# A change to a kernel

A Trainium2 kernel in raw Bass. Each change is traced through the code before it is run; then its result is given, and at the end why.

## The inputs

From the reference program:

~~~python
kernel_name = 'mk_xattn_ffn_d1_seqx_r4_fa3e8d'
~~~

The reference program's inputs, by name, type and shape:

~~~text
x: float32 [8, 256, 512]
fside_S2_0: float32 [256]
ctx_2048: float32 [8, 256, 512]
L0_xattn_k: float32 [32, 512]
L0_ffn_gate_w: float32 [8, 512]
L0_ffn_shared_wg: float32 [704, 512]
L0_ffn_shared_wu: float32 [704, 512]
L0_ffn_shared_wd: float32 [512, 704]
L0_ffn_exp_wg: float32 [8, 352, 512]
L0_ffn_exp_wu: float32 [8, 352, 512]
L0_ffn_exp_wd: float32 [8, 512, 352]
~~~

## The kernel

This version passes the check below. Parts that the changes do not touch are left out, as marked.

~~~python
from contextlib import ExitStack
import concourse.bass as bass
from concourse import mybir
ALU = mybir.AluOpType
ACT = mybir.ActivationFunctionType
AX_X = mybir.AxisListType.X
F32 = mybir.dt.float32
F16 = mybir.dt.float16
I32 = mybir.dt.int32
U32 = mybir.dt.uint32
P = 128
B, S, L = 8, 256, 512
NH = 8
H = S // NH
LB = L // P
HG = 8
G = H // HG
RG = HG * NH
TG = B * RG
Q = TG // P
T = B * S
COLS = B * NH * NH
E = 8
# ... lines 24 to 28 left out
SH_GU = LB * 2 * SFF
SH_W = SH_GU + SM * L
SH_PIECE = 1024
SH_PIECES = -(-SH_W // SH_PIECE)
EX_W = 2 * LB * FF + FK * L
EX_PARTS = 4
EX_PIECE = EX_W // EX_PARTS
# ... lines 36 to 40 left out
ROUTE_SCALE = 2.5
WS = 256.0
# ... lines 43 to 51 stand in the diff
    pair_rows = nc.dram_tensor("pair_rows", [TROWS, L], F32).ap()
    table = nc.dram_tensor("pair_table", [TROWS, 2], I32).ap()
    with ExitStack() as stack:
        def sb(name, shape, dt):
            return stack.enter_context(nc.sbuf_tensor(name, shape, dt))
        def sem(name):
            return stack.enter_context(nc.semaphore(name))
        ps = stack.enter_context(nc.psum_tensor("banks", [P, 8, 512], F32))
        arena = sb("arena", [P, E * EX_W], F32)
        place = [0]
        def carve(words):
# ... lines 63 to 79 stand in the diff
        gu_h, gu_l = shared_gu[:, 0:SH_GU // 2].bitcast(F16), shared_gu[:, SH_GU // 2:SH_GU].bitcast(F16)
        d_n = SH_W - SH_GU
        d_h, d_l = shared_d[:, 0:d_n // 2].bitcast(F16), shared_d[:, d_n // 2:d_n].bitcast(F16)
        experts = arena[:, :].bitcast(F16)
        x_tok = [sb(f"x_tok{i}", [P, Q, L], F32) for i in range(2)] + [x_tok2]
        normed = sb("normed", [P, Q, L], F32)
        mixT = sb("mixT", [P, LB * TG], F32)
        xfh = sb("xfh", [P, LB, TG], F16)
        xfl = sb("xfl", [P, LB, TG], F16)
# ... lines 89 to 91 left out
        hTh = sb("hTh", [P, SM, TG], F16)
        hTl = sb("hTl", [P, SM, TG], F16)
        stages = sb("stages", [P, 2 * EX_PIECE], F32)
        stage = [stages[:, 0:EX_PIECE], stages[:, EX_PIECE:2 * EX_PIECE],
                 x_tok[1].rearrange("p q l -> p (q l)")[:, 0:EX_PIECE], mixT[:, 0:EX_PIECE]]
        early = [e * EX_W + EX_W for e in range(3)]
        def raw_piece(e, c):
            if isinstance(e, int) and 1 <= e <= 2:
                return arena[:, early[e] + c * EX_PIECE:early[e] + (c + 1) * EX_PIECE]
            return stage[c]
        kept = [stages[:, 0:Q * L].rearrange("p (q l) -> p q l", q=Q)] * 2 + [ctx_tok, normed]
        con = sb("con", [P, CONST_W], F32)
        ident, block8, before, ones = (con[:, i * P:(i + 1) * P] for i in range(4))
# ... lines 105 to 112 left out
        gate_raw = sb("gate_raw", [P, LB * E], F32)
        gate_h = sb("gate_h", [P, LB * E], F16)
        gate_l = sb("gate_l", [P, LB * E], F16)
# ... lines 116 to 125 left out
        picked = sb("picked", [P, Q + 1, E], F16)
        masks16 = sb("masks16", [P, 2 * P], F16)
# ... lines 128 to 141 left out
        past, past_n = (mixT[0:1, EX_PIECE + i * SLOTS * E:EX_PIECE + (i + 1) * SLOTS * E]
                        .rearrange("p (t e) -> p t e", e=E) for i in range(2))
        t_start = mixT[0:1, EX_PIECE + 2 * SLOTS * E:EX_PIECE + 2 * SLOTS * E + SLOTS]
# ... lines 145 to 157 left out
        small_in = sem("small_in")
        x_in = [sem(f"x_in{g}") for g in range(G)]
# ... lines 160 to 168 stand in the diff
        base_stored = sem("base_stored")
        rows_kept = sem("rows_kept")
        rows_sent = sem("rows_sent")
        pads_sent = sem("pads_sent")
        pairs_stored = sem("pairs_stored")
        ids_in = [sem(f"ids_in{i}") for i in range(RING)]
# ... lines 175 to 184 stand in the diff
        v_ready = sem("v_ready")
        skip_ready = sem("skip_ready")
# ... lines 187 to 232 left out
        bank = [ps[:, i, :] for i in range(8)]
        GATE, UP = bank[4], bank[5]
# ... lines 235 to 254 left out
        turn_order += [("out", G - 1), ("rank", G - 2), ("xf", G - 1), ("rank", G - 1)]
        turn_read = [t for name, g in turn_order for t in turns_of(name, g)]
# ... lines 257 to 264 stand in the diff
            return min(SH_PIECE, SH_W - i * SH_PIECE) if isinstance(i, int) else SH_PIECE
        def shared_piece(i, down, gate_up):
            down_pieces = d_n // SH_PIECE
            if isinstance(i, int) and i < down_pieces:
                return down[:, i * SH_PIECE:(i + 1) * SH_PIECE]
            return gate_up[:, bass.ds((i - down_pieces) * SH_PIECE, shared_width(i))]
        def down_bank(g, q):
            return bank[4 + (q if isinstance(g, int) and g == G - 1 else q % 2)]
        def half_tile(m):
            return isinstance(m, int) and m == 0
# ... lines 275 to 277 left out
        pieces_after = [[divmod(i, EX_PARTS) for i in range(2 * EX_PARTS + sum(split_after[:m]),
                                                            2 * EX_PARTS + sum(split_after[:m + 1]))]
                        for m in range(SM)]
# ... lines 281 to 292 stand in the diff
                                 src.rearrange("(q t) r l -> t r q l", t=2)[b2]).then_inc(done, 16)
            def load_context(g):
                sp.wait_ge(skip_done, Q * g)
                load_rows(ctx_tok, ctx_rows[g], ctx_in[g])
            def load_hidden(g):
                sp.dma_start(cT[g % 2], ctx_hidden[g]).then_inc(cT_in[g], 16)
# ... lines 299 to 302 left out
            def load_shared(i, par):
                sp.dma_start(stage[par][:, 0:SH_PIECE], shared_w[:, bass.ds(i * SH_PIECE, SH_PIECE)]
                             ).then_inc(stage_in[par], 16)
            def next_shared(i, par):
                sp.wait_ge(shared_l, i - 1)
                load_shared(i, par)
            def load_piece(e, c):
                done = early_in[e - 1][c] if isinstance(e, int) and 1 <= e <= 2 else stage_in[c]
                sp.dma_start(raw_piece(e, c), expert_w[bass.ds(e, 1), :, c * EX_PIECE:(c + 1) * EX_PIECE]
                             .rearrange("e p n -> (e p) n")).then_inc(done, 16)
            def load_expert(e, *parts):
                before = 0 if isinstance(e, int) and e == 3 else e - 1
# ... lines 315 to 318 left out
            sp.dma_start(con[:], consts).then_inc(const_in, 16)
            sp.dma_start(filt_all, krev).then_inc(filt_all_in, 16)
# ... lines 321 to 333 stand in the diff
            sp.dma_start(table, table0).then_inc(init_done, 16)
            sp.dma_start(pair_rows[E * EROWS:TROWS, :], zeros).then_inc(init_done, 16)
# ... lines 336 to 343 stand in the diff
                    load_context(1)
                elif g < G - 1:
# ... lines 346 to 349 left out
                    sp.wait_ge(mix_done, HG * g)
                    load_hidden(g + 1)
                if g > 0:
                    if g == 1:
                        sp.wait_ge(shared_l, SH_PIECES)
                    elif g == 2:
# ... lines 356 to 370 stand in the diff
            sp.wait_ge(rows_sent, 16 * 2 * Q * 2)
            load_piece(0, 0)
# ... lines 373 to 375 left out
            sp.wait_ge(mix_done, H)
# ... lines 377 to 387 left out
            def load_tile(t, slot):
                r = sp.value_load(tile_row[0:1, bass.ds(t, 1)], min_val=0, max_val=TROWS - P)
                sp.dma_start(xg[slot], pair_rows[bass.ds(r, P), :]).then_inc(rows_in[slot], 16)
                sp.dma_start(ids[slot][:], table[bass.ds(r, P), :]).then_inc(ids_in[slot], 16)
# ... lines 392 to 402 left out
            with sp.Fori(0, TILES // RING - 1) as j:
# ... lines 404 to 409 left out
            sp.wait_ge(base_stored, 32 * G)
            sp.wait_ge(init_done, 48)
# ... lines 412 to 424 stand in the diff
            def place(q, k):
                return bass.IndirectOffsetOnAxis(ap=row[:, q, k:k + 1], axis=0)
# ... lines 427 to 434 left out
            def send_pads():
                for e in range(E):
                    behind = bass.IndirectOffsetOnAxis(ap=pad_row[:, e:e + 1], axis=0)
                    nc.gpsimd.indirect_dma_start(out=pair_rows, out_offset=behind, in_=normed[:, 0, :],
                                                 in_offset=None).then_inc(pads_sent, 16)
            def send_pairs():
                for q in range(Q):
# ... lines 442 to 496 stand in the diff
                    pool.wait_ge(init_done, 48)
                elif g < G - 1:
# ... lines 499 to 505 left out
            def add_tile(t, slot):
                pool.wait_ge(r_y, t + 1)
                if not isinstance(t, int) or t > 0:
# ... lines 509 to 511 left out
                nc.gpsimd.indirect_dma_start(
                    out=out, out_offset=bass.IndirectOffsetOnAxis(ap=ids[slot][:, 0:1], axis=0),
                    in_=yg[slot], in_offset=None, compute_op=ALU.add).then_inc(added, 16)
            add_tile(0, 0)
            with pool.Fori(0, (TILES - 3) // RING) as j:
# ... lines 517 to 521 left out
        def _(pe):
            turn = [0]
            def take():
# ... lines 525 to 528 left out
                return bank[6 + k % 2]
            def split_products(dst, w, x, n, first=0, end=None):
                for k in range(first, end or n):
                    (wh, wl), (xh, xl) = w(k), x(k)
                    nc.tensor.matmul(dst, wh, xh, start=(k == 0), stop=False)
# ... lines 534 to 550 stand in the diff
                    last = nc.tensor.transpose(dst[:, lb * P:(lb + 1) * P], src(lb), ident)
                last.then_inc(done, 1)
# ... lines 553 to 561 left out
            def mix_out(g, tiles=range(Q)):
                pe.wait_ge(mix_done, HG * (g + 1))
                for q in tiles:
                    transpose_tile(take(), lambda lb: mixT[:, lb * TG + q * P:lb * TG + (q + 1) * P], outT_ready)
# ... lines 566 to 569 left out
            def logits(g):
# ... lines 571 to 573 left out
                for q in range(Q):
                    last = split_products(
                        t[:, q * E:(q + 1) * E],
                        lambda lb: (xfh[:, lb, q * P:(q + 1) * P], xfl[:, lb, q * P:(q + 1) * P]),
                        lambda lb: (gate_h[:, lb * E:(lb + 1) * E], gate_l[:, lb * E:(lb + 1) * E]), LB)
                last.then_inc(logit_ready, 1)
            def ranks(g):
# ... lines 581 to 583 left out
                for k in range(Q):
                    last = nc.tensor.matmul(t[:, (k + 1) * E:(Q + 1) * E].rearrange("p (q e) -> p q e", e=E), ones16,
                                            picked[:, k:k + 1, :].to_broadcast([P, Q - k, E]), start=False,
                                            stop=(k == Q - 1))
                last.then_inc(rank_ready, 1)
            def gate_up(g, m, banks=(GATE, UP), ahead=0):
                pe.wait_ge(hm_done, SM * g + m + 1 - ahead)
                if g > 0:
                    pe.wait_ge(base_ready, Q * g)
                for half, dst in enumerate(banks[0:1] if half_tile(m) else banks):
                    def weights(lb):
                        c = bass.ds(lb * 2 * SFF + half * (SFF - HALF) + m * P, P)
                        return gu_h[:, c], gu_l[:, c]
                    last = split_products(dst, weights, lambda lb: (xfh[:, lb, :], xfl[:, lb, :]), LB)
                last.then_inc(gu_ready, 1)
            def down(g, q, first=0, end=SM):
                if q >= 2 and g < G - 1 and first == 0:
                    pe.wait_ge(base_ready, Q * g + q - 1)
                rows = [slice(0, HALF if half_tile(k) else P) for k in range(SM)]
                terms = (down_bank(g, q),
                         lambda k: (hTh[rows[k], k, q * P:(q + 1) * P], hTl[rows[k], k, q * P:(q + 1) * P]),
                         lambda k: (d_h[rows[k], k * L:(k + 1) * L], d_l[rows[k], k * L:(k + 1) * L]), SM)
                if q == 0:
# ... lines 607 to 610 left out
                    last = split_products(*terms, first=SM - 1)
                else:
                    last = split_products(*terms, first=first, end=end)
# ... lines 614 to 616 left out
            prepare(0)
            for q in range(Q):
# ... lines 619 to 656 stand in the diff
                    down(g - 1, 1)
                    prepare(g + 1)
# ... lines 659 to 675 left out
            down(G - 2, 3, first=SM // 2)
            logits(G - 1)
            def weights_of(t):
                return pe.value_load(tile_w[0:1, bass.ds(t, 1)], min_val=0, max_val=(E - 1) * 2 * EX_W)
            def need_of(t):
                return pe.value_load(tile_need[0:1, t:t + 1], min_val=EX_PARTS, max_val=E * EX_PARTS)
            pe.wait_ge(prod_done, LB * H)
            pairs_of_banks = ((GATE, UP), (bank[0], bank[1]))
            gate_up(G - 1, 0)
            gate_up(G - 1, 1, pairs_of_banks[1], 1)
            ranks(G - 1)
            with pe.Fori(0, (SM - 2) // 2) as j:
                for u in range(2):
                    gate_up(G - 1, 2 + 2 * j + u, pairs_of_banks[u], 1)
            def tile_in(t, slot, n):
                pe.wait_ge(rows_in[slot], 16 * n)
                transpose_tile(bank[2], lambda lb: xg[slot][:, lb * P:(lb + 1) * P], r_xT)
# ... lines 693 to 698 left out
            def tile_gate_up(t, par, w):
                pe.wait_ge(r_xl, t + 1)
                for half in range(2):
                    last = split_products(
                        bank[half][:, 0:FF],
                        lambda lb: (xgh[par][:, lb * P:(lb + 1) * P], xgl[par][:, lb * P:(lb + 1) * P]),
                        lambda lb: (experts[:, bass.ds(w + (half * LB + lb) * FF, FF)],
                                    experts[:, bass.ds(w + EX_W + (half * LB + lb) * FF, FF)]), LB)
                last.then_inc(r_gu, 1)
            def tile_hidden(t):
                pe.wait_ge(r_hm, t + 1)
                for k in range(FK):
                    c = min(k * P, FF - P)
                    last = nc.tensor.transpose(bank[3][:, k * P:(k + 1) * P], hm[:, c:c + P], ident)
                last.then_inc(r_hT, 1)
            def tile_down(t, w):
                pe.wait_ge(r_hl, t + 1)
                if not isinstance(t, int) or t > 0:
                    pe.wait_ge(r_y, t)
                last = split_products(
                    bank[4],
                    lambda k: (hgh[:, k * P:(k + 1) * P], hgl[:, k * P:(k + 1) * P]),
                    lambda k: (experts[:, bass.ds(w + 2 * LB * FF + k * L, L)],
                               experts[:, bass.ds(w + EX_W + 2 * LB * FF + k * L, L)]), FK)
# ... lines 723 to 727 left out
            down(G - 1, 3, first=SM // 2)
# ... lines 729 to 742 left out
            with pe.Fori(1, (TILES - 3) // RING) as j:
# ... lines 744 to 753 left out
                tile_down(t - 1, weights_of(t - 1))
                tile_hidden(t)
# ... lines 756 to 768 stand in the diff
                                         scale=rstd[:, q:q + 1]).then_inc(done, 1)
# ... lines 770 to 777 left out
            def turned(g):
                if g >= 2:
                    act.wait_ge(mix_done, HG * (g - 1))
                for q in range(Q):
                    act.wait_ge(tokT_ready, Q * g + q + 1)
                    nc.scalar.copy(vT[g % 2].rearrange("p (a t) -> p a t", a=LB)[:, :, q * P:(q + 1) * P],
                                   turn_bank("prep", g, q).rearrange("p (a t) -> p a t", a=LB)
# ... lines 785 to 788 left out
            def normed_high(g, tiles=range(Q)):
                if g > 0:
                    act.wait_ge(gu_ready, SM * g)
                for q in tiles:
                    act.wait_ge(xfT_ready, Q * g + q + 1)
                    nc.scalar.copy(xfh[:, :, q * P:(q + 1) * P],
                                   turn_bank("xf", g, q).rearrange("p (a t) -> p a t", a=LB)).then_inc(xfh_ready, 1)
            def scores(g):
                act.wait_ge(logit_ready, g + 1)
                nc.scalar.activation(score[:], turn_bank("xf", g, Q)[:, 0:Q * E].rearrange("p (q e) -> p q e", e=E),
                                     ACT.Sigmoid, scale=1 / WS).then_inc(score_ready, 1)
            def gated(g, m, gate=GATE):
                act.wait_ge(gu_ready, SM * g + m + 1)
                p = slice(0, HALF if half_tile(m) else P)
                nc.scalar.activation(silu[p, :], gate[p, :], ACT.Silu, scale=1 / WS).then_inc(silu_ready, 1)
                act.wait_ge(hm_done, SM * g + m + 2)
                if g > 0:
                    act.wait_ge(down_ready, Q * g)
                nc.scalar.copy(hTh[p, bass.ds(m, 1), :].rearrange("p o t -> p (o t)"), hm[p, :]).then_inc(hh_ready, 1)
            def expert(e, *parts):
                for c in parts or range(EX_PARTS):
                    high = experts[:, e * (2 * EX_W) + c * EX_PIECE:e * (2 * EX_W) + (c + 1) * EX_PIECE]
# ... lines 811 to 816 left out
                    else:
                        shared = len(range(c, SH_PIECES, 2)) if c < 2 else 0
                        act.wait_ge(stage_in[c], 16 * (shared + max(e - 1, 1)))
                    nc.scalar.activation(high, raw_piece(e, c), ACT.Copy, scale=WS).then_inc(piece_h, 1)
            def shared(i, par, n):
                act.wait_ge(stage_in[par], 16 * n)
                raw = stage[par][:, 0:shared_width(i)]
# ... lines 824 to 848 stand in the diff
                else:
# ... lines 850 to 862 stand in the diff
                if g > 0:
                    gated(g - 1, SM - 1)
                if g < G - 1:
# ... lines 866 to 872 stand in the diff
            expert(0, 1, 2)
# ... lines 874 to 879 left out
            gates = (GATE, bank[0])
            for m in range(SM):
                gated(G - 1, m, gates[m % 2])
                for e, c in pieces_after[m]:
                    expert(e, c)
            def tile_high(t, par):
                act.wait_ge(r_xT, t + 1)
                nc.scalar.copy(xgh[par], bank[2]).then_inc(r_xh, 1)
# ... lines 888 to 891 left out
            def tile_silu(t):
                act.wait_ge(r_gu, t + 1)
                nc.scalar.activation(silu[:, 0:FF], bank[0][:, 0:FF], ACT.Silu, scale=1 / WS).then_inc(r_silu, 1)
            def tile_out(t, slot, n):
                act.wait_ge(ids_in[slot], 16 * n)
                act.wait_ge(r_down, t + 1)
                if not isinstance(t, int) or t >= RING:
                    act.wait_ge(added, 16 * (t - RING + 1))
                nc.scalar.activation(yg[slot], bank[4], ACT.Copy, scale=ids[slot][:, 1:2].bitcast(F32)
                                     ).then_inc(r_y, 1)
            def tile_hidden_high(t):
                act.wait_ge(r_hT, t + 1)
                nc.scalar.copy(hgh, bank[3][:, 0:FK * P]).then_inc(r_hh, 1)
# ... lines 905 to 917 left out
            with act.Fori(1, (TILES - 3) // RING) as j:
# ... lines 919 to 932 left out
        def _(dve):
            steps = [0]
            def link(*ins):
                for i in ins:
# ... lines 937 to 962 stand in the diff
                link(*[nc.vector.bn_aggr(meanvar[:, q, :], stats[:, q, :]) for q in range(Q)])
                nc.vector.tensor_scalar(var_eps[:], meanvar[:, :, 1], EPS, None, ALU.add).then_inc(var_ready, 1)
            def shift_by(done):
                nc.vector.scalar_tensor_tensor(out=shift[:], in0=meanvar[:, :, 0], scalar=-1.0, in1=rstd[:],
                                               op0=ALU.mult, op1=ALU.mult).then_inc(done, 1)
# ... lines 968 to 973 left out
            def skip_product(g, q):
# ... lines 975 to 978 left out
                nc.vector.scalar_tensor_tensor(out=skipped[q % 2][:], in0=ctx_tok[:, q, :], scalar=skip_col[:, g:g + 1],
                                               in1=normed[:, q, :], op0=ALU.mult, op1=ALU.mult).then_inc(skip_ready, 1)
            def skip_term(g, q):
# ... lines 982 to 985 left out
                t = nc.vector.tensor_tensor(c, turn_bank("prep", g, 2 * Q + q), c, ALU.mult)
                link(t)
                nc.vector.tensor_tensor(r, r, c, ALU.add).then_inc(skip_done, 1)
            def normed_low(g, tiles=range(Q)):
                for q in tiles:
                    dve.wait_ge(xfh_ready, Q * g + q + 1)
                    c = slice(q * P, (q + 1) * P)
                    nc.vector.tensor_tensor(xfl[:, :, c], turn_bank("xf", g, q).rearrange("p (a t) -> p a t", a=LB),
                                            xfh[:, :, c], ALU.subtract).then_inc(xfl_ready, 1)
            def pick(g):
# ... lines 996 to 999 left out
                shape = [P, Q, 2, E]
                for k in range(2):
                    shape = [P, Q, E]
                    i = nc.vector.tensor_tensor(onehot[:, :, k, :], iota8[:, None, :].to_broadcast(shape),
                                                topf[:, :, k:k + 1].to_broadcast(shape), ALU.is_equal)
                    link(i)
                nc.vector.tensor_tensor(picked[:, 0:Q, :], onehot[:, :, 0, :], onehot[:, :, 1, :], ALU.add
                                        ).then_inc(picked_ready, 1)
            def pairs(g):
# ... lines 1009 to 1013 left out
                link(nc.vector.tensor_tensor(rank[:], t[:, 0:Q * E].rearrange("p (q e) -> p q e", e=E),
                                             next_row[:, None, :].to_broadcast([P, Q, E]), ALU.add))
                nc.vector.tensor_tensor(next_row[:], next_row[:], t[:, Q * E:(Q + 1) * E], ALU.add
                                        ).then_inc(rank_used, 1)
                for k in range(2):
                    i = nc.vector.tensor_tensor(rankhot[:, :, k, :], onehot[:, :, k, :], rank[:], ALU.mult)
# ... lines 1020 to 1031 left out
            def tile_table():
# ... lines 1033 to 1038 left out
                shape = [1, SLOTS, E]
# ... lines 1040 to 1043 left out
                link(nc.vector.tensor_reduce(t_start, past_n[:], AX_X, ALU.add),
                     nc.vector.scalar_tensor_tensor(out=t_row[:], in0=t_exp[:], scalar=float(EROWS // P), in1=tile_no,
                                                    op0=ALU.mult, op1=ALU.add))
                link(nc.vector.tensor_tensor(t_row[:], t_row[:], t_start, ALU.subtract),
                     nc.vector.tensor_scalar(tile_w[:], t_exp[:], float(E - 1), float(2 * EX_W), ALU.min, ALU.mult))
                link(nc.vector.tensor_scalar(t_exp[:], t_exp[:], float(E - 1), None, ALU.min))
                link(nc.vector.tensor_scalar(tile_need[:], t_exp[:], float(EX_PARTS), float(EX_PARTS), ALU.mult, ALU.add))
                nc.vector.tensor_scalar(tile_row[:], t_row[:], float(E * EROWS // P), float(P), ALU.min, ALU.mult
                                        ).then_inc(tiles_ready, 1)
            def gated(g, m, up=UP):
                dve.wait_ge(silu_ready, SM * g + m + 1)
                if not isinstance(m, int) or SM * g + m > 0:
                    dve.wait_ge(hl_ready, SM * g + m)
                p = slice(0, HALF if half_tile(m) else P)
                if half_tile(m):
                    up = GATE[HALF:2 * HALF, :]
                nc.vector.scalar_tensor_tensor(out=hm[p, :], in0=up, scalar=1 / WS, in1=silu[p, :], op0=ALU.mult,
                                               op1=ALU.mult).then_inc(hm_done, 1)
                dve.wait_ge(hh_ready, SM * g + m + 1)
                one = "p o t -> p (o t)"
                nc.vector.tensor_tensor(hTl[p, bass.ds(m, 1), :].rearrange(one), hm[p, :],
                                        hTh[p, bass.ds(m, 1), :].rearrange(one), ALU.subtract).then_inc(hl_ready, 1)
            def add_shared(g, q):
                dve.wait_ge(down_ready, Q * g + q + 1)
                r = x_tok[g % 3][:, q, :]
                nc.vector.scalar_tensor_tensor(out=r, in0=down_bank(g, q), scalar=1 / WS, in1=r, op0=ALU.mult,
                                               op1=ALU.add).then_inc(base_ready, 1)
            def mixed(g):
                for q in range(Q):
# ... lines 1073 to 1076 left out
                    nc.vector.scalar_tensor_tensor(out=r, in0=turn_bank("out", g, q), scalar=1 / WS, in1=r,
                                                   op0=ALU.mult, op1=ALU.add).then_inc(x1_done, 1)
# ... lines 1079 to 1083 left out
            def expert_piece(e, c):
                at = e * (2 * EX_W) + c * EX_PIECE
                dve.wait_ge(piece_h, SH_PIECES + e * EX_PARTS + c + 1)
                nc.vector.scalar_tensor_tensor(
                    out=experts[:, bass.ds(at + EX_W, EX_PIECE)], in0=raw_piece(e, c), scalar=WS,
                    in1=experts[:, bass.ds(at, EX_PIECE)], op0=ALU.mult, op1=ALU.subtract).then_inc(piece_l, 1)
# ... lines 1090 to 1097 left out
            nc.vector.tensor_scalar(picked[:, Q, :], iota8, 0.0, None, ALU.mult)
            dve.wait_ge(gate_split_h, 1)
            nc.vector.scalar_tensor_tensor(out=gate_l[:], in0=gate_raw[:], scalar=WS, in1=gate_h[:], op0=ALU.mult,
                                           op1=ALU.subtract).then_inc(gate_split_l, 1)
            skip_product(0, 0)
            skip_product(0, 1)
# ... lines 1104 to 1115 stand in the diff
                    values(1)
                else:
# ... lines 1118 to 1131 stand in the diff
                finish(s0 + 2, 2, g)
                if g == 0:
                    skip_term(1, 0)
                    skip_term(1, 1)
# ... lines 1136 to 1150 stand in the diff
                    skip_term(1, 3)
                else:
                    if g == G - 1:
                        expert(0, 0)
                    gated(g - 1, SM - 1)
# ... lines 1156 to 1159 left out
                if 0 < g < G - 1:
# ... lines 1161 to 1163 left out
                    skip_product(g + 1, 1)
                    skip_term(g + 1, 0)
# ... lines 1166 to 1172 stand in the diff
            add_shared(G - 2, 0)
            mixed_shift(G - 1)
# ... lines 1175 to 1185 left out
            ups = (UP, bank[1])
            for m in range(SM):
                gated(G - 1, m, ups[m % 2])
# ... lines 1189 to 1194 left out
            def tile_low(t, par):
                dve.wait_ge(r_xh, t + 1)
                nc.vector.tensor_tensor(xgl[par], bank[2], xgh[par], ALU.subtract).then_inc(r_xl, 1)
# ... lines 1198 to 1202 left out
            def tile_gated(t):
                dve.wait_ge(r_silu, t + 1)
                nc.vector.scalar_tensor_tensor(out=hm[:, 0:FF], in0=bank[1][:, 0:FF], scalar=1 / WS,
                                               in1=silu[:, 0:FF], op0=ALU.mult, op1=ALU.mult).then_inc(r_hm, 1)
            def tile_hidden_low(t):
                dve.wait_ge(r_hh, t + 1)
                nc.vector.tensor_tensor(hgl, bank[3][:, 0:FK * P], hgh, ALU.subtract).then_inc(r_hl, 1)
# ... lines 1210 to 1219 left out
            with dve.Fori(1, (TILES - 3) // 2) as j:
# ... lines 1221 to 1288 left out
~~~

## The check

Each version is built for the chip and then run in the instruction-level simulator with its race detector on. The run must end, and the outputs must be finite and agree with the reference within bounds. A version can fail by a data race, a semaphore race, a deadlock, NaN or inf, wrong values, a read of memory that it has not written, or a refusal by the build. The simulator fills memory that was never written with NaN and refuses most reads of bytes that still belong to an earlier tile.

## Change 1, to the kernel above

~~~diff
--- before.py
+++ after.py
@@ -43,9 +43,11 @@
 SLOTS = -(-TILES // RING) * RING
 CONST_W = 4 * P + 20 + SLOTS + Q + 1
 KREV = L + P
+SPLITS = 3
+DVE_LOWS = (0, 3, 6)
 def xattn_moe(nc, x, ctx, ctx_hidden, skip, krev, gate_w, shared_w, expert_w, consts, table0, zeros, out):
-    scaled = nc.dram_tensor("scaled_filters", [H, KREV], F32).ap()
-    filters = bass.AP(scaled.tensor, 0, [[KREV, H], [1, P], [1, L]])
+    split_filters = nc.dram_tensor("split_filters", [H, 2 * KREV], F16).ap()
+    filters = bass.AP(split_filters.tensor, 0, [[2 * KREV, H], [1, P], [KREV, 2], [1, L]])
     x_rows = x.rearrange("b (g r) l -> g b r l", r=RG)
     ctx_rows = ctx.rearrange("b (g r) l -> g b r l", r=RG)
     out_rows = out[0:T, :].rearrange("(b g r) l -> g b r l", b=B, g=G)
@@ -63,17 +65,17 @@
             place[0] += words
             return arena[:, place[0] - words:place[0]]
         kv = [carve(LB * COLS) for _ in range(2)]
-        kvh = [carve(LB * COLS // 2).bitcast(F16) for _ in range(2)]
-        kvl = [carve(LB * COLS // 2).bitcast(F16) for _ in range(2)]
+        kvh = [carve(LB * COLS // 2).bitcast(F16) for _ in range(SPLITS)]
+        kvl = [carve(LB * COLS // 2).bitcast(F16) for _ in range(SPLITS)]
         prod = carve(LB * COLS)
         vT = [carve(LB * TG) for _ in range(2)]
         cT = [carve(LB * TG) for _ in range(2)]
-        filt_raw = [carve(L) for _ in range(2)]
-        fh = [carve(L // 2).bitcast(F16) for _ in range(2)]
-        fl = [carve(L // 2).bitcast(F16) for _ in range(2)]
+        filt_raw = carve(L).bitcast(F16)
+        filt = [carve(L).bitcast(F16) for _ in range(2)]
         ctx_tok = carve(Q * L).rearrange("p (q l) -> p q l", q=Q)
         x_tok2 = carve(Q * L).rearrange("p (q l) -> p q l", q=Q)
         filt_all = prod[0:H, 0:KREV]
+        filt_split = prod[0:H, KREV:2 * KREV].bitcast(F16)
         place[0] = E * EX_W - SH_W
         shared_gu = carve(SH_GU)
         shared_d = carve(SH_W - SH_GU)
@@ -160,9 +162,11 @@
         ctx_in = [sem(f"ctx_in{g}") for g in range(G)]
         cT_in = [sem(f"cT_in{g}") for g in range(G)]
         filt_all_in = sem("filt_all_in")
-        filt_scaled = sem("filt_scaled")
+        filt_split_l = sem("filt_split_l")
         filt_stored = sem("filt_stored")
-        filt_in = [sem(f"filt_in{i}") for i in range(2)]
+        filt_in = sem("filt_in")
+        filt_ready = sem("filt_ready")
+        filt_split_h = sem("filt_split_h")
         stage_in = [sem(f"stage_in{i}") for i in range(RING)]
         early_in = [[sem(f"early_in{e}{c}") for c in range(EX_PARTS)] for e in range(1, 3)]
         init_done = sem("init_done")
@@ -175,10 +179,9 @@
         rows_in = [sem(f"rows_in{i}") for i in range(RING)]
         added = sem("added")
         kv_ready = sem("kv_ready")
-        fh_ready = sem("fh_ready")
-        fl_ready = sem("fl_ready")
         kvh_ready = sem("kvh_ready")
-        kvl_ready = sem("kvl_ready")
+        kvl_by_dve = sem("kvl_by_dve")
+        kvl_by_pool = sem("kvl_by_pool")
         conv_ready = sem("conv_ready")
         prod_done = sem("prod_done")
         mix_done = sem("mix_done")
@@ -257,8 +260,11 @@
         def turn_bank(name, g, k):
             n = sum(len(list(turns_of(*w))) for w in turn_order[:turn_order.index((name, g))])
             return bank[6 + (n + k) % 2]
-        def backwards(v):
-            return bass.AP(v.tensor, v.offset + L - 1, [v.ap[0], [-1, L]])
+        def toeplitz(s, part, d):
+            return filt[s % 2][:, part * L + d * P:part * L + (d + 1) * P]
+        def low_done(s):
+            on_dve = sum(1 for i in DVE_LOWS if i <= s)
+            return (kvl_by_dve, on_dve) if s in DVE_LOWS else (kvl_by_pool, s + 1 - on_dve)
         def heads(v):
             return v.rearrange("p (a r) -> p a r", r=RG)
         def shared_width(i):
@@ -281,12 +287,10 @@
         block = stack.enter_context(nc.Block())
         @block.sync
         def _(sp):
-            def load_filter(s, par):
-                sp.dma_start(filt_raw[par], filters[bass.ds(s, 1), :, :].rearrange("o p l -> (o p) l")
-                             ).then_inc(filt_in[par], 16)
-            def next_filter(s, par):
-                sp.wait_ge(fl_ready, s - 1)
-                load_filter(s, par)
+            def load_filter(s):
+                if s > 0:
+                    sp.wait_ge(filt_ready, s)
+                sp.dma_start(filt_raw.rearrange("p (t l) -> p t l", t=2), filters[s]).then_inc(filt_in, 16)
             def load_rows(dst, src, done):
                 for b2 in range(2):
                     sp.dma_start(dst[b2 * RG:(b2 + 1) * RG, :, :],
@@ -321,13 +325,13 @@
             sp.dma_start(skip_col[:], skip).then_inc(small_in, 16)
             sp.dma_start(gate_raw[:], gate_w).then_inc(small_in, 16)
             load_rows(ctx_tok, ctx_rows[0], ctx_in[0])
-            sp.wait_ge(filt_scaled, 1)
-            sp.dma_start(scaled, filt_all).then_inc(filt_stored, 16)
+            sp.wait_ge(filt_split_l, 1)
+            sp.dma_start(split_filters, filt_split).then_inc(filt_stored, 16)
             load_rows(x_tok[1], x_rows[1], x_in[1])
             load_hidden(0)
             sp.wait_ge(filt_stored, 16)
-            load_filter(0, 0)
-            load_filter(1, 1)
+            load_filter(0)
+            load_filter(1)
             sp.wait_ge(cT_in[0], 16)
             load_shared(0, 0)
             load_shared(1, 1)
@@ -336,8 +340,7 @@
             sp.dma_start(out[T:T + P, :], zeros).then_inc(init_done, 16)
             for g in range(G):
                 s0 = g * HG
-                next_filter(s0 + 2, 0)
-                next_filter(s0 + 3, 1)
+                load_filter(s0 + 2)
                 if g == 0:
                     next_shared(2, 0)
                     load_hidden(1)
@@ -356,15 +359,11 @@
                         sp.wait_ge(rows_sent, 16 * 2 * Q)
                     sp.wait_ge(xf_ready, Q * g)
                     sp.dma_start(kept[g - 1], normed[:]).then_inc(rows_kept, 16)
-                for h in range(4, 6):
-                    next_filter(s0 + h, h % 2)
-                    if g == 0:
-                        next_shared(h - 1, (h - 1) % 2)
-                with sp.Fori(0, 2 if g < G - 1 else 1) as j:
-                    for u in range(2):
-                        next_filter(s0 + 6 + 2 * j + u, u)
-                        if g == 0:
-                            next_shared(5 + 2 * j + u, (1 + u) % 2)
+                for h in range(3, HG + 2):
+                    if s0 + h < H:
+                        load_filter(s0 + h)
+                    if g == 0 and h < SH_PIECES:
+                        next_shared(h, h % 2)
                 if 0 < g < G - 1:
                     sp.wait_ge(base_ready, Q * g)
                     store(out_rows[g - 1], x_tok[(g - 1) % 3], base_stored)
@@ -412,13 +411,25 @@
             sp.wait_ge(added, 16 * TILES)
         @block.gpsimd
         def _(pool):
-            def outer(s, h, g, par):
-                v = heads(vT[g % 2])[:, :, bass.ds(h * NH, NH)]
-                c = heads(cT[g % 2])[:, :, bass.ds(h * NH, NH)]
+            def outer(s):
+                g, h = divmod(s, HG)
+                v = heads(vT[g % 2])[:, :, h * NH:(h + 1) * NH]
+                c = heads(cT[g % 2])[:, :, h * NH:(h + 1) * NH]
                 shape = [P, LB * B, NH, NH]
-                nc.gpsimd.tensor_tensor(kv[par].rearrange("p (a i j) -> p a i j", i=NH, j=NH),
-                                        v[:, :, :, None].to_broadcast(shape), c[:, :, None, :].to_broadcast(shape),
+                if s >= 2:
+                    pool.wait_ge(*low_done(s - 2))
+                nc.gpsimd.tensor_tensor(kv[s % 2].rearrange("p (a j i) -> p a j i", i=NH, j=NH),
+                                        v[:, :, None, :].to_broadcast(shape), c[:, :, :, None].to_broadcast(shape),
                                         ALU.mult).then_inc(kv_ready, 1)
+            def low_parts(s):
+                if s not in DVE_LOWS:
+                    pool.wait_ge(kvh_ready, s + 1)
+                    nc.gpsimd.tensor_tensor(kvl[s % SPLITS], kv[s % 2], kvh[s % SPLITS], ALU.subtract
+                                            ).then_inc(kvl_by_pool, 1)
+            def filter_low():
+                pool.wait_ge(filt_split_h, 2)
+                nc.gpsimd.tensor_tensor(filt_split[:, KREV:2 * KREV], filt_all, filt_split[:, 0:KREV], ALU.subtract
+                                        ).then_inc(filt_split_l, 1)
             def inverse_root(n):
                 pool.wait_ge(var_ready, n + 1)
                 nc.gpsimd.tensor_tensor(rstd[:], var_eps[:], minus_half, ALU.pow).then_inc(rstd_ready, 1)
@@ -442,55 +453,46 @@
                     for k in range(2):
                         nc.gpsimd.indirect_dma_start(out=table, out_offset=place(q, k), in_=pair[:, q, k, :],
                                                      in_offset=None).then_inc(pairs_stored, 16)
-            def filter_low(s, par):
-                pool.wait_ge(fh_ready, s + 1)
-                nc.gpsimd.tensor_tensor(fl[par], backwards(filt_raw[par]), fh[par], ALU.subtract).then_inc(fl_ready, 1)
             def piece(i, par):
                 width = shared_width(i)
                 pool.wait_ge(piece_h, i + 1)
                 nc.gpsimd.tensor_tensor(shared_piece(i, d_l, gu_l), stage[par][:, 0:width], shared_piece(i, d_h, gu_h),
                                         ALU.subtract).then_inc(shared_l, 1)
+            filter_low()
             pool.wait_ge(const_in, 16)
             inverse_root(0)
             pool.wait_ge(tokT_done, Q)
             pool.wait_ge(cT_in[0], 16)
-            outer(0, 0, 0, 0)
-            filter_low(0, 0)
-            outer(1, 1, 0, 1)
-            filter_low(1, 1)
+            outer(0)
+            outer(1)
             for g in range(G):
                 s0 = g * HG
-                pool.wait_ge(kvl_ready, s0 + 1)
-                outer(s0 + 2, 2, g, 0)
+                low_parts(s0)
+                outer(s0 + 2)
                 if g == 0:
                     piece(0, 0)
                 inverse_root(2 * g if g > 0 else 1)
-                filter_low(s0 + 2, 0)
-                pool.wait_ge(kvl_ready, s0 + 2)
-                outer(s0 + 3, 3, g, 1)
+                low_parts(s0 + 1)
+                outer(s0 + 3)
                 if g == 0:
                     piece(1, 1)
-                filter_low(s0 + 3, 1)
-                if g == 0:
                     piece(2, 0)
                 elif g >= 2:
                     send_pairs()
-                with pool.Fori(0, 2) as j:
-                    for u in range(2):
-                        pool.wait_ge(kvl_ready, s0 + 3 + 2 * j + u)
-                        outer(s0 + 4 + 2 * j + u, 4 + 2 * j + u, g, u)
-                        if g == 0:
-                            piece(3 + 2 * j + u, (1 + u) % 2)
-                        filter_low(s0 + 4 + 2 * j + u, u)
+                for h in range(2, HG - 2):
+                    low_parts(s0 + h)
+                    outer(s0 + h + 2)
+                    if g == 0:
+                        piece(h + 1, (h + 1) % 2)
+                low_parts(s0 + HG - 2)
+                low_parts(s0 + HG - 1)
                 if 0 < g < G - 1:
                     inverse_root(2 * g + 1)
                 if g < G - 1:
                     pool.wait_ge(tokT_done, Q * (g + 2))
                     pool.wait_ge(cT_in[g + 1], 16)
-                    for h in range(2):
-                        pool.wait_ge(kvl_ready, s0 + HG + h - 1)
-                        outer(s0 + HG + h, h, g + 1, h)
-                        filter_low(s0 + HG + h, h)
+                    outer(s0 + HG)
+                    outer(s0 + HG + 1)
                 if g == 0:
                     piece(7, 1)
                     piece(8, 0)
@@ -534,17 +536,17 @@
                     nc.tensor.matmul(dst, wh, xl, start=False, stop=False)
                     last = nc.tensor.matmul(dst, wl, xh, start=False, stop=(k == n - 1))
                 return last
-            def convolve(s, par, first=False, blocks=range(LB)):
+            def convolve(s, blocks=range(LB)):
                 if blocks[0] == 0:
-                    pe.wait_ge(kvl_ready, s + 1)
-                    pe.wait_ge(fl_ready, s + 1)
+                    pe.wait_ge(*low_done(s))
+                    pe.wait_ge(filt_ready, s + 1)
+                high, low = kvh[s % SPLITS], kvl[s % SPLITS]
                 for n in blocks:
-                    if not first:
+                    if s > 0:
                         pe.wait_ge(prod_done, LB * s - LB + 1 + n)
                     last = split_products(
-                        bank[n],
-                        lambda m: (fh[par][:, (n - m) * P:(n - m + 1) * P], fl[par][:, (n - m) * P:(n - m + 1) * P]),
-                        lambda m: (kvh[par][:, m * COLS:(m + 1) * COLS], kvl[par][:, m * COLS:(m + 1) * COLS]), n + 1)
+                        bank[n], lambda m: (toeplitz(s, 0, n - m), toeplitz(s, 1, n - m)),
+                        lambda m: (high[:, m * COLS:(m + 1) * COLS], low[:, m * COLS:(m + 1) * COLS]), n + 1)
                     last.then_inc(conv_ready, 1)
             def transpose_tile(dst, src, done):
                 for lb in range(LB):
@@ -619,38 +621,37 @@
                 skip_sum(0, q)
             for g in range(G):
                 s0 = g * HG
-                convolve(s0, 0, first=(g == 0))
+                convolve(s0)
                 if g > 0:
                     mix_out(g - 1)
-                convolve(s0 + 1, 1)
+                convolve(s0 + 1)
                 if g == 1:
                     pe.wait_ge(shared_l, SH_PIECES)
                 if g > 0:
                     normed_out(g - 1, 0)
                     normed_out(g - 1, 1)
                 if g > 0:
-                    convolve(s0 + 2, 0, blocks=range(0, LB - 1))
+                    convolve(s0 + 2, range(0, LB - 1))
                     normed_out(g - 1, 2)
                     normed_out(g - 1, 3)
-                    convolve(s0 + 2, 0, blocks=range(LB - 1, LB))
+                    convolve(s0 + 2, range(LB - 1, LB))
                     logits(g - 1)
                     gate_up(g - 1, 0)
                 else:
-                    convolve(s0 + 2, 0)
+                    convolve(s0 + 2)
                     prepare(1)
                     skip_sum(1, 0)
                     skip_sum(1, 1)
-                convolve(s0 + 3, 1)
+                convolve(s0 + 3)
                 if g > 0:
                     gate_up(g - 1, 1)
                 else:
                     skip_sum(1, 2)
                     skip_sum(1, 3)
-                with pe.Fori(0, 2) as j:
-                    for u in range(2):
-                        convolve(s0 + 4 + 2 * j + u, u)
-                        if g > 0:
-                            gate_up(g - 1, 2 + 2 * j + u)
+                for h in range(4, HG):
+                    convolve(s0 + h)
+                    if g > 0:
+                        gate_up(g - 1, h - 2)
                 if 0 < g < G - 1:
                     ranks(g - 1)
                     down(g - 1, 0)
@@ -756,13 +757,24 @@
             tile_down(TILES - 1, weights_of(TILES - 1))
         @block.scalar
         def _(act):
-            def high_parts(s, par, n, reuse=True):
-                act.wait_ge(filt_in[par], 16 * n)
-                if reuse:
-                    act.wait_ge(conv_ready, LB * s - LB)
-                nc.scalar.activation(fh[par], backwards(filt_raw[par]), ACT.Copy).then_inc(fh_ready, 1)
+            def turn_filter(s):
+                act.wait_ge(filt_in, 16 * (s + 1))
+                if s >= 2:
+                    act.wait_ge(conv_ready, LB * (s - 1))
+                back = bass.AP(filt_raw.tensor, filt_raw.offset + L - 1, [filt_raw.ap[0], [L, 2], [-1, L]])
+                nc.scalar.activation(filt[s % 2].rearrange("p (t l) -> p t l", t=2), back, ACT.Copy
+                                     ).then_inc(filt_ready, 1)
+            def high_parts(s):
+                if s < 2:
+                    turn_filter(s)
                 act.wait_ge(kv_ready, s + 1)
-                nc.scalar.activation(kvh[par], kv[par], ACT.Copy).then_inc(kvh_ready, 1)
+                if s >= SPLITS:
+                    act.wait_ge(conv_ready, LB * (s - SPLITS + 1))
+                nc.scalar.activation(kvh[s % SPLITS], kv[s % 2], ACT.Copy).then_inc(kvh_ready, 1)
+                if s >= 3:
+                    turn_filter(s - 1)
+                if s == H - 1:
+                    turn_filter(s)
             def layer_norm(src, done):
                 for q in range(Q):
                     nc.scalar.activation(normed[:, q, :], src[:, q, :], ACT.Identity, bias=shift[:, q:q + 1],
@@ -824,25 +836,26 @@
                 nc.scalar.activation(shared_piece(i, d_h, gu_h), raw, ACT.Copy, scale=WS)
                 nc.scalar.activation(raw, raw, ACT.Copy, scale=WS).then_inc(piece_h, 1)
             act.wait_ge(filt_all_in, 16)
-            nc.scalar.activation(filt_all, filt_all, ACT.Copy, scale=WS).then_inc(filt_scaled, 1)
+            nc.scalar.activation(filt_split[:, 0:KREV], filt_all, ACT.Copy, scale=WS).then_inc(filt_split_h, 1)
+            nc.scalar.activation(filt_all, filt_all, ACT.Copy, scale=WS).then_inc(filt_split_h, 1)
             act.wait_ge(small_in, 32)
             nc.scalar.activation(gate_h[:], gate_raw[:], ACT.Copy, scale=WS).then_inc(gate_split_h, 1)
             values(0)
             turned(0)
-            high_parts(0, 0, 1, reuse=False)
+            high_parts(0)
             for g in range(G):
                 s0 = g * HG
-                high_parts(s0 + 1, 1, s0 // 2 + 1, reuse=(g > 0))
+                high_parts(s0 + 1)
                 if g == 0:
                     shared(0, 0, 1)
                     shared(1, 1, 1)
-                high_parts(s0 + 2, 0, s0 // 2 + 2)
+                high_parts(s0 + 2)
                 if g == 0:
                     values(1)
                 else:
                     feed_norm(g - 1)
                     normed_high(g - 1, range(0, 2))
-                high_parts(s0 + 3, 1, s0 // 2 + 2)
+                high_parts(s0 + 3)
                 if g == 0:
                     shared(2, 0, 2)
                     turned(1)
@@ -850,13 +863,12 @@
                     normed_high(g - 1, range(2, Q))
                     scores(g - 1)
                     gated(g - 1, 0)
-                with act.Fori(0, 2) as j:
-                    for u in range(2):
-                        if g == 0:
-                            shared(3 + 2 * j + u, (1 + u) % 2, j + 2 + u)
-                        high_parts(s0 + 4 + 2 * j + u, u, s0 // 2 + 3 + j)
-                        if g > 0:
-                            gated(g - 1, 1 + 2 * j + u)
+                for h in range(4, HG):
+                    if g == 0:
+                        shared(h - 1, (h - 1) % 2, (h - 1) // 2 + 1)
+                    high_parts(s0 + h)
+                    if g > 0:
+                        gated(g - 1, h - 3)
                 if g == G - 1:
                     act.wait_ge(mix_done, H)
                     expert(0, 0)
@@ -866,7 +878,7 @@
                     if g > 0:
                         values(g + 1)
                         turned(g + 1)
-                    high_parts(s0 + HG, 0, s0 // 2 + HG // 2 + 1)
+                    high_parts(s0 + HG)
                 if g == 0:
                     shared(7, 1, 4)
                     shared(8, 0, 5)
@@ -937,26 +949,28 @@
                     i.then_inc(dve_step, 1)
                     steps[0] += 1
                 dve.wait_ge(dve_step, steps[0])
-            def low_parts(s, par):
-                dve.wait_ge(kvh_ready, s + 1)
-                nc.vector.tensor_tensor(kvl[par], kv[par], kvh[par], ALU.subtract).then_inc(kvl_ready, 1)
+            def low_parts(s):
+                if s in DVE_LOWS:
+                    dve.wait_ge(kvh_ready, s + 1)
+                    nc.vector.tensor_tensor(kvl[s % SPLITS], kv[s % 2], kvh[s % SPLITS], ALU.subtract
+                                            ).then_inc(kvl_by_dve, 1)
             def finish(s, h, g):
                 products(s, h, g)
                 total(s, h)
             def products(s, h, g):
-                if not isinstance(s, int) or s > 0:
+                if s > 0:
                     dve.wait_ge(mix_done, s)
                 for n in range(LB):
                     dve.wait_ge(conv_ready, LB * s + n + 1)
-                    c = heads(cT[g % 2])[:, n * B:(n + 1) * B, bass.ds(h * NH, NH)]
+                    c = heads(cT[g % 2])[:, n * B:(n + 1) * B, h * NH:(h + 1) * NH]
                     nc.vector.tensor_tensor(
-                        prod[:, n * COLS:(n + 1) * COLS].rearrange("p (b i j) -> p b i j", i=NH, j=NH),
-                        bank[n].rearrange("p (b i j) -> p b i j", i=NH, j=NH),
-                        c[:, :, :, None].to_broadcast([P, B, NH, NH]), ALU.mult).then_inc(prod_done, 1)
+                        prod[:, n * COLS:(n + 1) * COLS].rearrange("p (b j i) -> p b j i", i=NH, j=NH),
+                        bank[n].rearrange("p (b j i) -> p b j i", i=NH, j=NH),
+                        c[:, :, None, :].to_broadcast([P, B, NH, NH]), ALU.mult).then_inc(prod_done, 1)
             def total(s, h):
                 dve.wait_ge(prod_done, LB * s + LB)
-                nc.vector.tensor_reduce(heads(mixT)[:, :, bass.ds(h * NH, NH)],
-                                        prod.rearrange("p (a i j) -> p a j i", i=NH, j=NH), AX_X, ALU.add
+                nc.vector.tensor_reduce(heads(mixT)[:, :, h * NH:(h + 1) * NH],
+                                        prod.rearrange("p (a j i) -> p a j i", i=NH, j=NH), AX_X, ALU.add
                                         ).then_inc(mix_done, 1)
             def moments(src):
                 link(*[nc.vector.bn_stats(stats[:, q, :], src[:, q, :]) for q in range(Q)])
@@ -1104,12 +1118,12 @@
             value_moments(1)
             skip_term(0, 0)
             skip_term(0, 1)
-            low_parts(0, 0)
+            low_parts(0)
             skip_term(0, 2)
             skip_term(0, 3)
             for g in range(G):
                 s0 = g * HG
-                low_parts(s0 + 1, 1)
+                low_parts(s0 + 1)
                 products(s0, 0, g)
                 if g == 0:
                     total(s0, 0)
@@ -1118,14 +1132,14 @@
                     mixed(g - 1)
                     total(s0, 0)
                     mixed_shift(g - 1)
-                low_parts(s0 + 2, 0)
+                low_parts(s0 + 2)
                 products(s0 + 1, 1, g)
                 if g > 0:
                     normed_low(g - 1, range(0, 2))
                 total(s0 + 1, 1)
                 if g > 0:
                     normed_low(g - 1, range(2, Q))
-                low_parts(s0 + 3, 1)
+                low_parts(s0 + 3)
                 if g == 0:
                     skip_product(1, 0)
                     skip_product(1, 1)
@@ -1136,15 +1150,13 @@
                 else:
                     pick(g - 1)
                     gated(g - 1, 0)
-                with dve.Fori(0, 2) as j:
-                    for u in range(2):
-                        h = 4 + 2 * j + u
-                        low_parts(s0 + h, u)
-                        finish(s0 + h - 1, h - 1, g)
-                        if g > 0:
-                            gated(g - 1, 1 + 2 * j + u)
+                for h in range(4, HG):
+                    low_parts(s0 + h)
+                    finish(s0 + h - 1, h - 1, g)
+                    if g > 0:
+                        gated(g - 1, h - 3)
                 if g == 0:
-                    low_parts(s0 + HG, 0)
+                    low_parts(s0 + HG)
                 finish(s0 + HG - 1, HG - 1, g)
                 if g == 0:
                     skip_term(1, 2)
@@ -1166,7 +1178,7 @@
                     add_shared(g - 1, 2)
                     skip_term(g + 1, 1)
                     skip_term(g + 1, 2)
-                    low_parts(s0 + HG, 0)
+                    low_parts(s0 + HG)
                     add_shared(g - 1, 3)
                     skip_term(g + 1, 3)
             mixed(G - 1)
~~~

### Trace

1. Hunks in diff order.
 - Constants: `SPLITS`, `DVE_LOWS`; DRAM `split_filters` [32, 1280] F16, viewed by `filters` as [H, P, 2, L].
 - Carves: `kvh`, `kvl` two to three slots; one `filt_raw`, two `filt`; `filt_split` inside `prod`.
 - Semaphores: `filt_split_l`, `filt_split_h`, `filt_in`, `filt_ready`, `kvl_by_dve`, `kvl_by_pool` replace six others.
 - Helpers `toeplitz`, `low_done` replace `backwards`.
 - SP: `load_filter(s)` gated by `filt_ready`; loops unrolled.
 - Pool: `outer` with order (a j i), `low_parts`, `filter_low`; loops unrolled.
 - PE: `convolve` waits on `low_done(s)` and `filt_ready`; loops unrolled.
 - ACT: `turn_filter` inside `high_parts`; filter split at the start.
 - DVE: `low_parts` only for 0, 3, 6; `products`, `total` with order (j i).

2. Space. Is the arena growth safe? H=32, COLS=512, TG=512, Q=4. New carve: kv 4096, kvh 3072, kvl 3072, prod 2048, vT 4096, cT 4096, filt_raw 512, filt 1024, ctx_tok 2048, x_tok2 2048, which is 26112 words, against 24576 before. The limit is `E * EX_W - SH_W`, and FF and SFF are in lines left out, so the total cannot be compared with certainty. Values consistent with the printed counts (SFF=704, FF=352) would give 34816 - 8704 = 26112, an exact fit. No fault shown.

3. Filter values. ACT writes F16(256·f), then scales `filt_all` in place; `filt_split_h` reaches 2; Pool subtracts into columns 640 to 1279; `filt_split_l` reaches 1; SP stores and waits for `filt_stored` 16. The DRAM view reaches p + l = 638 < 640 within each part. `back` starts at L-1 with steps [L, 2], [-1, L], so each half is reversed separately and `toeplitz` picks the old blocks. `prod` is overwritten by DVE only after a `conv_ready` that follows this chain. Closed.

4. Index order. kv[a,j,i] = v_i·c_j, prod[a,j,i] = conv·c_i, and the reduction runs over the last axis i, giving index j. The old code computed the same sum with i and j stored the other way. Closed.

5. Slot reuse. `outer(s)` waits for `low_done(s - 2)`, which implies the ACT copy too. For s=7 that helper gives Pool count 8-3=5, matching lows 1, 2, 4, 5, 7. `kvh[s % 3]` waits for `conv_ready` 4(s-2), so convolve s-3 is finished; `kvl` inherits that through `kvh_ready`. `filt[s % 2]` waits for 4(s-1), so convolve s-2 is finished. `filt_raw` has one DMA in flight, because `load_filter(s)` waits for `filt_ready` s; this also keeps `filt_in` exact, as the Trainium skill asks when DMAs share a semaphore. Closed.

6. Which ACT call turns which filter? `high_parts(0)` and `(1)` turn 0 and 1; `high_parts(2)` turns none; `if s >= 3: turn_filter(s - 1)` makes `high_parts(s)` turn s-1; only `if s == H - 1` turns s as well. So convolve(s), which waits for `filt_ready` s+1, depends on `high_parts(s + 1)` for 2 ≤ s ≤ 30. Does anything ACT does between `high_parts(s)` and `high_parts(s + 1)` need a PE instruction that sits behind convolve(s)?

7. Group 0, first trips. Convolve(2) needs turn 2 in `high_parts(3)`, after `values(1)`; `high_parts(3)` needs `kv_ready` 4 and `conv_ready` 4. Pool reaches `outer(3)` after `low_parts(1)` and piece 0. Then piece 2 needs `shared(2, 0, 2)`, after `high_parts(3)`, and `low_parts(2)` follows. No cycle visible. Convolve(3) needs turn 3 in `high_parts(4)`, after `turned(1)`, which needs `prepare(1)`; PE issues that before convolve(3). Convolve(7) needs turn 7 in `high_parts(8)`; group 0 has neither `gated` nor a late `turned` before it, so it proceeds. SP keeps pace: `load_filter(8)` waits for turn 7, then piece 8 loads, and ACT wants piece 8 only after `high_parts(8)`. Closed for g=0.

8. Group 1, middle trips. s0=8. Convolve(8+h) needs turn 8+h in `high_parts(8+h+1)`, which ACT issues after `gated(0, h - 3)`. For h=4 that is `gated(0, 1)`, needing `gate_up(0, 1)`, which PE issues after convolve(11), ahead of convolve(12). DVE's `gated(0, 1)` follows `finish(11)`, also ahead. For h=6, `gated(0, 3)` needs `gate_up(0, 3)`, issued after convolve(13). Each closes by one place.

9. Group 1, last trip h=7. PE runs:
`convolve(s0 + h)` = convolve(15), then `gate_up(g - 1, h - 2)` = gate_up(0, 5). The gate_up indices run 0 to 5, so SM = 6. Before its first block, convolve(15) has `pe.wait_ge(filt_ready, s + 1)`, value 16.
ACT runs `high_parts(15)`, whose turn is 14, leaving `filt_ready` at 15; 15 is not H-1. Then `gated(0, 4)`, which needs gate_up(0, 4), issued after convolve(14): satisfied. The loop ends. Next come the unchanged lines `if g > 0: gated(g - 1, SM - 1)`, that is `gated(0, 5)`, starting with `act.wait_ge(gu_ready, SM * g + m + 1)`, value 6. The increment to 6 belongs to gate_up(0, 5), behind convolve(15) on PE.
Turn 15 is called only in `high_parts(16)`, written after that `gated`, and after `values(2)` and `turned(2)`.

10. Can either side escape? PE issues in its program order, and convolve(15) waits before its first block, so gate_up(0, 5) cannot be reached. ACT's queue is strict FIFO according to the Trainium skill, so turn 15 cannot pass the wait for `gu_ready` 6. `filt_ready` is incremented only by `turn_filter`; `gu_ready` only by `gate_up`. The lines left out between 788 and 917 on ACT hold no position between `high_parts(15)` and `gated(0, 5)`: the diff's context and the printed lines are adjacent there. The cycle is closed: `filt_ready` 15 against 16, `gu_ready` 5 against 6.

11. A second cycle lies behind it: `turned(2)` waits for `tokT_ready` of `prepare(2)`, which PE issues after `down(0, 1)`, also behind convolve(15). In the old code `high_parts(15)` turned filter 15 itself, so the wait was met early. The last group has the special case `s == H - 1`, so it does not meet this; group 2 would, at convolve(23).

12. Weighing. Values, layout, slot reuse and semaphore counts hold on the printed lines; the exact space total is open. The cycle in step 9 depends on no timing: PE stops at convolve(15) waiting for ACT's filter 15, and ACT stops at `gated(0, 5)` waiting for PE's gate_up(0, 5). The forecast is a deadlock in group 1, with no earlier failure found in group 0.

Verdict before the run: it deadlocks (chance of passing: 3 in 100).

### Result

The version deadlocked.

~~~text
DeadlockException: Deadlock detected!
simulate(): machine quiescent with 13 timeline(s) still parked — deadlock:
  Core 0: ACT waits for PE, PE waits for ACT.
  The program has branches, so an instruction said to be still to come may never run.
  Core 0: ACT is stuck at I-6132 (Activation, kernel.py:815): gu_ready (Sem176) is 5 and must be >= 6. PE I-1859 (Matmult, kernel.py:537) would add 1, but comes 54 instructions after I-1801, where PE is stuck; 16 more instructions would add to it.
  Core 0: PE is stuck at I-1801 (EventSemaphore, just before kernel.py:535): filt_ready (Sem118) is 15 and must be >= 16. ACT I-6156 (Activation, kernel.py:765) would add 1, but comes 15 instructions after I-6132, where ACT is 
~~~

## Trying a fix

Step 9 found this fault: ACT waits in gated(0, 5) with gu_ready 5 against 6, PE in convolve(15) with filt_ready 15 against 16. Each group's last filter needs its turn before that gated call; high_parts can supply it, which also covers group 2.

~~~diff
--- before.py
+++ after.py
@@ -772,7 +772,7 @@
                     act.wait_ge(conv_ready, LB * (s - SPLITS + 1))
                 nc.scalar.activation(kvh[s % SPLITS], kv[s % 2], ACT.Copy).then_inc(kvh_ready, 1)
-                if s >= 3:
+                if s >= 3 and s % HG > 0:
                     turn_filter(s - 1)
-                if s == H - 1:
+                if s % HG == HG - 1:
                     turn_filter(s)
             def layer_norm(src, done):
~~~

Filters 7, 15, 23 and 31 are turned in their own high_parts call, and the next group's first call skips the repeat, so 32 turns stay in order. Turn 15 waits for conv_ready 56, already implied by the preceding gated(0, 3), whose gate_up follows convolve(13). Its load waits only for turn 14. Later groups and the expert phase, hidden until now, may hold a race or a wait among left-out lines. Chance of passing: 77 in 100.

The patched version passed the check.

The passing run confirms the reordered turns through group 2 and the expert phase in the simulator; the patched version was not run on a chip. The patch cures the fault and keeps the rest of the change. It gives up the one-call delay of turns 7, 15 and 23. "Each group's last filter needs its turn before that gated call" is too broad: group 0 has no such call, so moving turn 7 was not needed.

## Why change 1 failed

The deciding rule is in the code: each queue waits for an increment that stands behind the other's wait. The Trainium skill's PSUM page says that ScalarE's queue is strict FIFO and that MATMULs start and complete in program order, so the same program would hang on a chip (not run).

The kernel before the change turned filter 15 in `high_parts(15)` itself, ahead of `gated(0, 5)`.

The trace in hindsight. The forecast was right. Steps 9 and 10 decided it, and both hold.

Step 2 rests on left-out widths (SFF=704, FF=352 are assumed). The failing run does not settle the doubt about space, since it stopped before its values were compared; the patched version, which has the same carves and passed, does. With the same filter and layout lines, it also bears out the values of steps 3 to 5 in the simulator.

Step 11's second cycle, through `turned(2)`, and the repeat at `convolve(23)` are absent from the patched version, which turns 15 and 23 before those waits.

To carry over. When a change moves a producer's work later in its queue, list every wait that now precedes it on that engine, in the middle of each loop and at its ends, and check that none needs, directly or through another engine, an instruction queued behind the consumer's wait.
